# A change to a kernel

A Trainium2 kernel in raw Bass. Each change is traced through the code before it is run; then its result is given, and at the end why.

## The inputs

From the reference program:

~~~python
kernel_name = 'mk_perceiver_d1_seqx_r2_09b28c'
~~~

The reference program's inputs, by name, type and shape:

~~~text
x: float32 [8, 128, 512]
ctx_1024: float32 [8, 2048, 512]
L0_xattn_Wq: float32 [512, 512]
L0_xattn_Wk: float32 [512, 512]
L0_xattn_Wv: float32 [512, 512]
L0_xattn_Wo: float32 [512, 512]
L0_xattn_bo: float32 [512]
L0_attn_wq: float32 [512, 1024]
L0_attn_wk_down: float32 [512, 64]
L0_attn_wv_down: float32 [512, 64]
L0_attn_wk_up: float32 [32, 128]
L0_attn_wv_up: float32 [32, 128]
L0_attn_wo: float32 [1024, 512]
L0_ffn_Wg: float32 [512, 8]
L0_ffn_Wu: float32 [8, 512, 1024]
L0_ffn_Wd: float32 [8, 1024, 512]
L0_ffn_W1: float32 [512, 1024]
L0_ffn_W2: float32 [1024, 512]
~~~

## The kernel

This version passes the check below. Parts that the changes do not touch are left out, as marked.

~~~python
from contextlib import ExitStack
import concourse.bass as bass
from concourse import mybir
F32 = mybir.dt.float32
F32R = mybir.dt.float32r
U32 = mybir.dt.uint32
ALU = mybir.AluOpType
ACT = mybir.ActivationFunctionType
AX_X = mybir.AxisListType.X
P = 128
EPS = 1e-5
B, T, D = 8, 128, 512
M = 2048
XH, XD = 8, 64
SH, SKV, SD, LAT = 8, 2, 128, 32
REP = SH // SKV
E, F = 8, 1024
MAX_TILES = B * T // P + (2 * B * T - E) // P + E
ROWS = MAX_TILES + 2
DC = D // P
PAIRS = XH // 2
QT = 512
NQ = M // QT
MT = M // P
X_SCALE = XD ** -0.5
S_SCALE = SD ** -0.5
AHEAD = 1
CH = 8
EARLY = 4
TOKEN, WEIGHT, WIDE = D, D + 1, D + 2
def weight_chunk(up, down, i):
    if i < DC:
        return up[:, i, :]
    return down[:, 2 * (i - DC):2 * (i - DC) + 2, :].rearrange("p f n -> p (f n)")
def weight_source(up_ap, down_ap, i):
    if i < DC:
        return up_ap[i * P:(i + 1) * P, :]
    return down_ap[2 * (i - DC) * P:2 * (i - DC + 1) * P, :].rearrange("(f p) n -> p f n", p=P)
def raw_chunk(raw_u, raw_d, i):
    if i < DC:
        return raw_u[:, i, :]
    return raw_d[:, 2 * (i - DC):2 * (i - DC) + 2, :]
def cross_attention(nc, x_ap, ctx_ap, wq_ap, wk_ap, wv_ap, wxo_ap, q_dram, o_dram, rows_dram, wxo, wxo_in):
    with ExitStack() as ctx:
        def sb(name, shape, dt):
            return ctx.enter_context(nc.sbuf_tensor(name, shape, dt))
        def sem(name):
            return ctx.enter_context(nc.semaphore(name))
        wk = sb("wk", [P, 2, DC, D], F32R)
        wv = sb("wv", [P, 2, DC, D], F32R)
        stage = sb("stage", [P, 2, 2, QT], F32)
        ctx_h = sb("ctx_h", [P, 2, DC, QT], F32R)
        ctx_l = sb("ctx_l", [P, 2, DC, QT], F32R)
        kT = sb("kT", [P, 2, PAIRS, M], F32R)
        vt = sb("vt", [P, MT, D], F32)
        qa = sb("qa", [P, XH, T], F32R)
        qb = sb("qb", [P, XH, T], F32R)
        probs = sb("probs", [P, 2, M], F32)
        pT = sb("pT", [P, 2, MT, P], F32)
        on = sb("on", [P, PAIRS, P], F32)
        ident = sb("ident", [P, P], F32)
        one = sb("one", [P, 1], F32)
        mhalf = sb("mhalf", [P, 1], F32)
# ... lines 64 to 79 left out
        ps_s = ctx.enter_context(nc.psum_tensor("ps_s", [P, 4, 512], F32))
        ps_t = ctx.enter_context(nc.psum_tensor("ps_t", [P, 3, 4, P], F32))
        ps_o = ctx.enter_context(nc.psum_tensor("ps_o", [P, PAIRS, P], F32))
# ... lines 83 to 106 left out
        raw_in = [sem("raw_in0"), sem("raw_in1")]
        hi_done = sem("hi_done")
        split_done = sem("split_done")
# ... lines 110 to 127 left out
        o_stored = sem("o_stored")
        HB = B // 2
        HT = HB * T
        ZB = 4
        LB = NQ * DC // 2
        GQ = PAIRS + QT // P
        GB = NQ * GQ
        block = ctx.enter_context(nc.Block())
        @block.sync
        def _(sp):
            def load_ctx(b, k, slot):
                sp.dma_start(stage[:, slot], ctx_ap[bass.ds(b, 1), k // 2, :, 2 * (k % 2):2 * (k % 2) + 2, :]
                             .rearrange("o p c m -> (o p) c m")).then_inc(raw_in[slot], 16)
            def load_weight(raw, ap, i, count):
                sp.dma_start(raw[:, 2 * i:2 * i + 2, :], ap[2 * i * P:(2 * i + 2) * P, :].rearrange("(c p) n -> p c n", p=P)) \
                    .then_inc(count[i], 16)
            for i in range(2):
                load_weight(wk_raw, wk_ap, i, wk_in)
                load_ctx(0, i, i)
            for i in range(2):
                load_weight(wv_raw, wv_ap, i, wv_in)
            sp.dma_start(x_all[:, 0:HB], x_ap[0:HB].rearrange("b t d -> t b d")).then_inc(x_in[0], 16)
            for k in range(2, 4):
                sp.wait_ge(first_split, k - 1)
                load_ctx(0, k, k % 2)
            sp.dma_start(wq, wq_ap.rearrange("(c p) n -> p c n", p=P)).then_inc(wq_in, 16)
            sp.dma_start(x_all[:, HB:B], x_ap[HB:B].rearrange("b t d -> t b d")).then_inc(x_in[1], 16)
            sp.wait_ge(zero_ok, 2)
            for b in range(B):
                for k in range(LB):
                    if b or k >= 4:
                        sp.wait_ge(split_done, b * LB + (k - 1))
                        load_ctx(b, k, k % 2)
                for n in range(B * T // P + (b - 1) * ZB, min(B * T // P + b * ZB, ROWS)) if b else ():
                    sp.dma_start(rows_dram[n], blank).then_inc(zeroed, 16)
            sp.wait_ge(zeroed, 16 * (ROWS - B * T // P))
            sp.dma_start(wxo[:, :, :], wxo_ap.rearrange("(c p) n -> p c n", p=P)).then_inc(wxo_in, 16)
            sp.wait_ge(wxo_in, 16)
        @block.gpsimd
        def _(pool):
            for count in (s_done, exp_done, pT_even, pT_odd, r_copied, on_done, o_stored):
                pool.sem_inc(count, AHEAD)
            pool.sem_inc(split_done, 2)
            pool.memset(one[:, :], 1.0).then_inc(ident_ok, 1)
            pool.memset(blank, 0.0).then_inc(zero_ok, 1)
            pool.wait_ge(zero_ok, 1)
            pool.memset(blank[:, TOKEN:TOKEN + 1], float(B * T)).then_inc(zero_ok, 1)
            pool.memset(mhalf[:, :], -0.5).then_inc(ident_ok, 1)
            pool.memset(ident[:, :], 0.0).then_inc(ident_ok, 1)
            pool.wait_ge(ident_ok, 3)
            pool.affine_select(out=ident[:, :], in_=ident[:, :], compare_op=ALU.not_equal, fill=1.0, base=0,
                               pattern=[[-1, P]], channel_multiplier=1).then_inc(ident_ok, 1)
            pool.wait_ge(ident_ok, 4)
            def split(hi, lo, raw, done, before):
                nc.gpsimd.tensor_tensor(hi, raw, one[:, 0:1].unsqueeze(2).broadcast_to([P, 2, QT]),
                                        ALU.mult).then_inc(hi_done, 1)
                pool.wait_ge(hi_done, before + 1)
                nc.gpsimd.tensor_tensor(lo, raw, hi, ALU.subtract).then_inc(done, 1)
            def split_ctx(b, k):
                g, c = k // 2, 2 * (k % 2)
                if c == 0:
                    pool.wait_ge(proj_done, b * GB + GQ * (g + 1))
                pool.wait_ge(raw_in[k % 2], b * (16 * LB // 2) + 16 * (k // 2 + 1))
                split(ctx_h[:, g % 2, c:c + 2, :], ctx_l[:, g % 2, c:c + 2, :], stage[:, k % 2], split_done, b * LB + k)
            def root(half):
                pool.wait_ge(bn_done, (2 * HB + 1) * (half + 1))
                seqs = slice(half * HB, (half + 1) * HB)
                nc.gpsimd.tensor_tensor(rstd[:, seqs], rstd[:, seqs], mhalf[:, :].broadcast_to([P, HB]), ALU.pow) \
                    .then_inc(rstd_done, 1)
            for i in range(2):
                pool.wait_ge(wv_in[i], 16)
                split(wv[:, 0, 2 * i:2 * i + 2, :], wv[:, 1, 2 * i:2 * i + 2, :], wv_raw[:, 2 * i:2 * i + 2, :], wv_split, i)
            split_ctx(0, 2)
            root(0)
            split_ctx(0, 3)
            root(1)
            for k in range(4, LB):
                split_ctx(0, k)
            for b in range(1, B):
                for k in range(LB):
                    split_ctx(b, k)
# ... lines 209 to 239 left out
            def arrive_first(c):
                if c % 2 == 0:
                    pe.wait_ge(wk_split, c // 2 + 1)
                    pe.wait_ge(first_split, c // 2 + 1)
# ... lines 244 to 339 left out
        def _(act):
# ... lines 341 to 366 left out
            def batch(b, opening):
                def exps(h):
                    act.wait_ge(nmax_done, b * XH + (h + 1))
                    for j in range(2):
                        nc.scalar.activation(probs[:, h % 2, j * 1024:(j + 1) * 1024], ps_s[:, 2 * j:2 * j + 2, :],
                                             ACT.Exp, bias=nmax[:, h:h + 1], scale=X_SCALE,
                                             accum_out=rsum[:, h, j:j + 1]).then_inc(exp_done, 1)
                if not opening:
                    act.wait_ge(s_done, AHEAD + b * (2 * XH))
                    load_queries(b)
                for g in range(NQ):
                    half = g - 1 if opening and 1 <= g <= 2 else None
                    if opening and g == NQ - 1:
                        act.wait_ge(q_stored, 16 * 4)
                        load_queries(b)
                    keys = slice(g * QT, (g + 1) * QT)
                    for p in range(PAIRS):
                        act.wait_ge(proj_done, b * GB + (GQ * (g + 2) + p + 1))
                        nc.scalar.activation(kT[0:XD, 0, p, keys], ps_s[0:XD, p, :], ACT.Copy)
                        nc.scalar.activation(kT[XD:P, 1, p, keys], ps_s[XD:P, p, :], ACT.Copy).then_inc(k_hi, 1)
                        if half is not None and p >= 2:
                            query_hi(half * PAIRS + p - 2)
                    for t in range(4):
                        if g == NQ - 1 and t == 3:
                            exps(0)
                        act.wait_ge(proj_done, b * GB + (GQ * (g + 2) + PAIRS + t + 1))
                        nc.scalar.activation(vt[:, 4 * g + t, :], ps_v[:, t % 2, :], ACT.Copy).then_inc(v_copied, 1)
                        if half is not None and t < 2:
                            query_hi(half * PAIRS + t + 2)
                    if half is not None:
                        store_queries(half)
                def copy_odd(p):
                    for j in range(4):
                        act.wait_ge(t_done, b * (4 * XH) + (4 * (2 * p + 1) + j + 1))
                        nc.scalar.activation(pT[:, 1, 4 * j:4 * j + 4, :], ps_t[:, (4 * (2 * p + 1) + j) % 3, :, :], ACT.Copy) \
                            .then_inc(pT_odd, 1)
                for p in range(PAIRS):
                    if p:
                        copy_odd(p - 1)
                        exps(2 * p)
                    exps(2 * p + 1)
                copy_odd(PAIRS - 1)
                act.wait_ge(on_done, AHEAD + b + 1)
                act.dma_start(o_dram[bass.ds(b, 1)].rearrange("o p h t -> (o p) h t"), on[:, :, :]) \
                    .then_inc(o_stored, 16)
            for b in range(B):
                batch(b, b == 0)
            act.wait_ge(o_stored, AHEAD + 16 * B)
        @block.vector
        def _(dve):
            for i in range(2):
# ... lines 418 to 424 left out
            def statistics(half):
# ... lines 426 to 430 left out
                for i, n in enumerate(seqs):
                    dve.wait_ge(bn_done, before + i + 1)
                    nc.vector.bn_aggr(mv[:, n, :], stats[:, n, :]).then_inc(bn_done, 1)
                dve.wait_ge(bn_done, before + 2 * HB)
                nc.vector.tensor_scalar(rstd[:, half * HB:(half + 1) * HB], mv[:, half * HB:(half + 1) * HB, 1], EPS,
                                        None, ALU.add).then_inc(bn_done, 1)
# ... lines 437 to 453 left out
            def batch(b, opening):
                for g in range(NQ):
                    half = g - 1 if opening and 1 <= g <= 2 else None
                    keys = slice(g * QT, (g + 1) * QT)
                    if opening and g == 0:
                        statistics(0)
                    for p in range(PAIRS):
                        dve.wait_ge(k_hi, b * (NQ * PAIRS) + (PAIRS * g + p + 1))
                        nc.vector.tensor_tensor(kT[XD:P, 0, p, keys], ps_s[0:XD, p, :], kT[0:XD, 0, p, keys],
                                                ALU.subtract)
                        nc.vector.tensor_tensor(kT[0:XD, 1, p, keys], ps_s[XD:P, p, :], kT[XD:P, 1, p, keys],
                                                ALU.subtract).then_inc(k_lo, 1)
                        if half is not None:
                            if p < 2:
                                copy_xT(half * HB + 2 * p)
                                copy_xT(half * HB + 2 * p + 1)
                            else:
                                query_low(half * PAIRS + p - 2)
                    if half is not None:
                        query_low(half * PAIRS + 2)
                        query_low(half * PAIRS + 3)
                    if opening and g == 0:
                        normalise(0)
                        statistics(1)
                    if opening and g == 1:
                        normalise(1)
                def maxes(h):
                    for j in range(2):
                        dve.wait_ge(s_done, AHEAD + b * (2 * XH) + (2 * h + j + 1))
                        nc.vector.tensor_reduce(smax[:, h, j:j + 1], ps_s[:, 2 * j:2 * j + 2, :]
                                                .rearrange("p a n -> p (a n)"), AX_X, ALU.max).then_inc(max_done, 1)
                    dve.wait_ge(max_done, b * (2 * XH) + 2 * (h + 1))
                    nc.vector.tensor_scalar(nmax[:, h:h + 1], smax[:, h, 0:1], smax[:, h, 1:2], -X_SCALE,
                                            ALU.max, ALU.mult).then_inc(nmax_done, 1)
                def copy_even(p):
                    for j in range(4):
                        dve.wait_ge(t_done, b * (4 * XH) + (4 * (2 * p) + j + 1))
                        nc.vector.tensor_copy(pT[:, 0, 4 * j:4 * j + 4, :], ps_t[:, (4 * (2 * p) + j) % 3, :, :]).then_inc(pT_even, 1)
                for p in range(PAIRS):
                    maxes(2 * p)
                    maxes(2 * p + 1)
                    copy_even(p)
                dve.wait_ge(exp_done, AHEAD + (b + 1) * (2 * XH))
                nc.vector.tensor_tensor(rtot[:, :], rsum[:, :, 0], rsum[:, :, 1], ALU.add).then_inc(sum_done, 1)
                dve.wait_ge(sum_done, 2 * b + 1)
                nc.vector.reciprocal(rinv[:, :], rtot[:, :]).then_inc(sum_done, 1)
                dve.wait_ge(sum_done, 2 * b + 2)
                dve.wait_ge(o_stored, AHEAD + b * 16)
                nc.vector.tensor_copy(spread[:, :, :], rinv[:, :].unsqueeze(2).broadcast_to([P, XH, XD])) \
                    .then_inc(spread_done, 1)
                dve.wait_ge(r_done, b + 1)
                nc.vector.tensor_copy(on[:, :, :], ps_r).then_inc(r_copied, 1)
                dve.wait_ge(r_copied, b + (AHEAD + 1))
                nc.vector.tensor_tensor(on[:, :, :], ps_o[:, :, :], on[:, :, :], ALU.mult).then_inc(on_done, 1)
            for b in range(B):
                batch(b, b == 0)
def self_attention(nc, x_ap, bo_ap, wxo, wxo_in, wq_ap, wkd_ap, wvd_ap, wku_ap, wvu_ap, wo_ap, wg_ap, up_ap, down_ap,
                   o_dram, x2, xn3, logits, hu, hd, lu, ld, rowT_h, rowT_l, gT_h, gT_l, raw_in, hi_done, lo_done, one):
    with ExitStack() as ctx:
        def sb(name, shape, dt=F32):
            return ctx.enter_context(nc.sbuf_tensor(name, shape, dt))
        def sem(name):
            return ctx.enter_context(nc.semaphore(name))
        HB = B // 2
        RL = REP * LAT
        FC = F // P
        NH = F // 512
# ... lines 521 to 532 left out
        ident = sb("ident2", [P, P])
        ident_r = sb("ident2r", [P, P], F32R)
        mask = sb("mask", [P, P])
        mask_r = sb("mask_r", [P, REP, P], F32R)
        mhalf = sb("mhalf2", [P, 1])
        hold = sb("hold", [P, 1])
        o_in = sb("o_in", [P, B, PAIRS, P])
        xnT = sb("xnT", [P, B, DC, T])
        qlT = sb("qlT", [P, SKV, B * T])
        stats = sb("stats2", [P, 2, 6])
# ... lines 543 to 548 left out
        x3T = wqlT[:, :, :].rearrange("p a (c t) -> p a c t", c=DC)
        wqT = qlT[:, :, :].rearrange("p g (a n) -> p (g a) n", n=D)
        kl = wq[:, :, :].rearrange("p c (g n) -> p c g n", g=SKV)
        spent = o_in[:, :, :, :].rearrange("p s h t -> p (s h t)")
        sm = spent[:, 0:2048].rearrange("p (b g r t) -> p b g r t", b=2, g=SKV, r=REP)
        pT = spent[:, 2048:3072].rearrange("p (g r t) -> p g r t", g=SKV, r=REP)
        uT = spent[:, 3072:3328].rearrange("p (g t) -> p g t", g=SKV)
        vl = spent[:, 3328:3840].rearrange("p (s n) -> p s n", s=B)
        gelu_out = wxo[:, 2:4, :]
        def raw_part(i, flat=True):
            part = wxo[:, 2 * (i % 2):2 * (i % 2) + 2, :]
            return part.rearrange("p f n -> p (f n)") if flat or i < DC else part
        banks = [ctx.enter_context(nc.psum_tensor(f"bank{i}", [P, 512], F32)) for i in range(8)]
        ORDER = []
        def fills(name, i):
            ORDER.append((name, i))
# ... lines 565 to 605 left out
        PLACE = {}
# ... lines 607 to 611 left out
        def bank(name):
            return banks[PLACE[name][0]][:, :]
        def await_filled(eng, name):
            i, n = PLACE[name]
            eng.wait_ge(filled[i], n + 1)
        def await_copied(eng, name):
            i, n = PLACE[name]
            eng.wait_ge(copied[i], n + 1)
        def await_empty(eng, name):
            i, n = PLACE[name]
            if n:
                eng.wait_ge(copied[i], n)
        def fill(mm, name):
            assert PLACE[name][1] == len(seen[PLACE[name][0]])
            seen[PLACE[name][0]].append(name)
            mm.then_inc(filled[PLACE[name][0]], 1)
        def copy(ins, name):
            ins.then_inc(copied[PLACE[name][0]], 1)
# ... lines 630 to 634 left out
        wg_in = sem("wg_in")
        consts = sem("consts")
        rounded = sem("rounded")
        o_got = [sem("o_got0"), sem("o_got1"), sem("o_got2")]
        x_got = [sem("x_got0"), sem("x_got1")]
        xb_done = sem("xb_done")
        kl_zero = sem("kl_zero")
# ... lines 642 to 654 left out
        def _(sp):
            sp.dma_start(bo[:, :], bo_ap.rearrange("(a n) -> a n", a=1).broadcast_to([P, D])).then_inc(bo_in, 16)
            for i, ap in enumerate((wku_ap, wvu_ap)):
                sp.dma_start(wup[:, i, :], ap).then_inc(wup_in, 16)
            sp.wait_ge(x_got[1], 16)
            sp.dma_start(wq[:, :, :], wq_ap.rearrange("(c p) n -> p c n", p=P)).then_inc(wq_in, 16)
            for w, ap in ((wkd, wkd_ap), (wvd, wvd_ap)):
                sp.dma_start(w[:, :, :], ap.rearrange("(c p) n -> p c n", p=P)).then_inc(wkv_in, 16)
            sp.dma_start(wo[:, :, :], wo_ap.rearrange("(c p) n -> p c n", p=P)).then_inc(wo_in, 16)
            sp.dma_start(wg[:, :, :], wg_ap.rearrange("(c p) n -> p c n", p=P)).then_inc(wg_in, 16)
            for i in range(CH):
                if i == 0:
                    await_filled(sp, f"out{B - 1}")
                if i >= 2:
                    sp.wait_ge(lo_done, i - 1)
                sp.dma_start(raw_part(i, False), weight_source(up_ap[0], down_ap[0], i)) \
                    .then_inc(raw_in[i], 16)
            for i in range(CH):
                sp.wait_ge(raw_in[i], 16)
        @block.gpsimd
        def _(pool):
            pool.memset(mhalf[:, :], -0.5).then_inc(consts, 1)
            pool.memset(ident[:, :], 0.0).then_inc(consts, 1)
            pool.memset(mask[:, :], 0.0).then_inc(consts, 1)
            pool.memset(one[:, :], 1.0).then_inc(one_set, 1)
            pool.wait_ge(consts, 3)
            pool.affine_select(out=ident[:, :], in_=ident[:, :], compare_op=ALU.not_equal, fill=1.0, base=0,
                               pattern=[[-1, P]], channel_multiplier=1).then_inc(consts, 1)
            pool.affine_select(out=mask[:, :], in_=mask[:, :], compare_op=ALU.is_ge, fill=-(2.0 ** 100), base=0,
                               pattern=[[-1, P]], channel_multiplier=1).then_inc(consts, 1)
            pool.wait_ge(bo_in, 16)
            for s in range(B):
                pool.wait_ge(x_got[s // HB], 16)
                nc.gpsimd.tensor_tensor(x2[:, s, :], x2[:, s, :], bo[:, :], ALU.add).then_inc(xb_done, 1)
                pool.wait_ge(var_done, s + 1)
                nc.gpsimd.tensor_tensor(rstd[:, s % 2, :], rstd[:, s % 2, :], mhalf[:, :], ALU.pow) \
                    .then_inc(rstd_done, 1)
            await_filled(pool, f"wqT{SH - 1}")
            pool.memset(kl, 0.0).then_inc(kl_zero, 1)
            pool.wait_ge(one_set, 1)
            def split(i):
                pool.wait_ge(raw_in[i], 16)
                nc.gpsimd.tensor_tensor(weight_chunk(hu, hd, i), raw_part(i),
                                        one[:, 0:1].broadcast_to([P, F]), ALU.mult).then_inc(hi_done, 1)
                pool.wait_ge(hi_done, i + 1)
                nc.gpsimd.tensor_tensor(weight_chunk(lu, ld, i), raw_part(i), weight_chunk(hu, hd, i),
                                        ALU.subtract).then_inc(lo_done, 1)
            for i in range(CH - 2):
                split(i)
            for s in range(B):
                pool.wait_ge(var_done, s + (B + 1))
                nc.gpsimd.tensor_tensor(rstd[:, s % 2, :], rstd[:, s % 2, :], mhalf[:, :], ALU.pow).then_inc(rstd_done, 1)
                if s < 2:
                    split(CH - 2 + s)
        @block.tensor
        def _(pe):
            def accumulate(out, pieces):
                for c, (w, m) in enumerate(pieces):
                    mm = nc.tensor.matmul(out, w, m, start=(c == 0), stop=(c == len(pieces) - 1))
                return mm
            def transpose_all(name, tiles):
                for c, tile in enumerate(tiles):
                    mm = nc.tensor.transpose(bank(name)[:, c * P:(c + 1) * P], tile, ident[:, :])
                fill(mm, name)
            def cross_out(s):
                name = f"out{s}"
                pe.wait_ge(o_got[0 if s == 0 else 1 if s < HB else 2], 16)
                await_empty(pe, name)
                fill(accumulate(bank(name), [(o_in[:, s, p, :], wxo[:, p, :]) for p in range(PAIRS)]), name)
            def turn_norm(name, s, wait):
                await_empty(pe, name)
                pe.wait_ge(xn_done, wait)
                transpose_all(name, [xn3[:, s, c * P:(c + 1) * P] for c in range(DC)])
# ... lines 728 to 734 left out
            def turn_query_weight(h):
                await_empty(pe, f"wqT{h}")
                transpose_all(f"wqT{h}", [wq[:, c, h * SD:(h + 1) * SD] for c in range(DC)])
# ... lines 738 to 746 left out
            def turn_folded(g):
                await_empty(pe, f"wql{g}")
                await_copied(pe, f"wqlT{g}")
                transpose_all(f"wql{g}", [wqlT[:, g, c * P:(c + 1) * P] for c in range(DC)])
# ... lines 751 to 756 left out
            def normed(half, c):
                return xnT[:, half * HB:(half + 1) * HB, c, :]
# ... lines 759 to 803 left out
            def self_out(s):
                await_empty(pe, f"wo{s}")
                await_copied(pe, f"u{s}")
                fill(accumulate(bank(f"wo{s}"), [(uT[:, g, :], wol[:, g, :]) for g in range(SKV)]), f"wo{s}")
# ... lines 808 to 918 left out
        def _(act):
# ... lines 920 to 937 left out
            def exps(s):
                par = s % 2
                for g in range(SKV):
                    act.wait_ge(nmx_done, s * SKV + (g + 1))
                    for r in range(REP):
                        ins = nc.scalar.activation(sm[:, par, g, r, :], bank(f"sc{s}{g}")[:, r * T:(r + 1) * T],
                                                   ACT.Exp, bias=nmx[:, par, g, r:r + 1], scale=S_SCALE,
                                                   accum_out=sums[:, par, g, r:r + 1])
                    copy(ins, f"sc{s}{g}")
            for n, (a, b) in enumerate(((0, 1), (1, HB), (HB, B))):
                act.dma_start(o_in[:, a:b], o_dram[a:b].rearrange("s p h t -> p s h t")).then_inc(o_got[n], 16)
                if n < 2:
                    seqs = slice(n * HB, (n + 1) * HB)
                    act.dma_start(x2[:, seqs, :], x_ap[seqs].rearrange("s t d -> t s d")).then_inc(x_got[n], 16)
            act.wait_ge(consts, 5)
            nc.scalar.activation(ident_r[:, :], ident[:, :], ACT.Copy).then_inc(rounded, 1)
            nc.scalar.activation(mask_r[:, :, :], mask[:, :].unsqueeze(1).broadcast_to([P, REP, P]), ACT.Copy) \
                .then_inc(rounded, 1)
# ... lines 956 to 959 left out
            for c in range(DC):
                nc.scalar.activation(wkd4[:, c].rearrange("p g (r l) -> p g r l", r=REP),
                                     wkd[:, c, :].rearrange("p (g l) -> p g l", g=SKV).unsqueeze(2)
                                     .broadcast_to([P, SKV, REP, LAT]), ACT.Copy).then_inc(wkd4_done, 1)
            take("wqT0", wqT[:, 0, :])
            take(f"xT{B - 1}", xnT[:, B - 1])
# ... lines 966 to 1010 left out
            def link(ins):
                steps[0] += 1
                ins.then_inc(dve_step, 1)
                dve.wait_ge(dve_step, steps[0])
# ... lines 1015 to 1085 left out
                    copy(nc.vector.tensor_tensor(x2[:, late, :], bank(f"dn{late}"), x2[:, late, :], ALU.add), f"dn{late}")
                await_filled(dve, f"lg{s}")
                copy(nc.vector.tensor_copy(logits[:, s, :], bank(f"lg{s}")[:, 0:E]), f"lg{s}")
def experts(nc, room, up_ap, down_ap, out_ap, rows_dram, x2, xn3, logits, hu0, hd0, lu0, ld0,
            rowT_h, rowT_l, gT_h, gT_l, raw_in, hi_done, lo_done):
    with ExitStack() as ctx:
        def sb(name, shape, dt=F32):
            return ctx.enter_context(nc.sbuf_tensor(name, shape, dt))
        def sem(name):
            return ctx.enter_context(nc.semaphore(name))
        FC = F // P
        NT = B * T // P
        NH = F // 512
        hu = [hu0, sb("hu1", [P, DC, F], F32R)]
        hd = [hd0, sb("hd1", [P, FC, D], F32R)]
        lu = [lu0, sb("lu1", [P, DC, F], F32R)]
        ld = [ld0, sb("ld1", [P, FC, D], F32R)]
        raw_u = sb("raw_u", [P, DC, F])
        raw_d = sb("raw_d", [P, FC, D])
        ident = sb("ident3", [P, P])
        before = sb("before", [P, P])
        ones = sb("ones3", [P, P])
        row = sb("row", [P, WIDE])
        y, g = room[:, 1, :], room[:, 2:4, :]
        token = sb("token", [P, NT])
# ... lines 1111 to 1133 left out
        up_ps = ctx.enter_context(nc.psum_tensor("up_ps", [P, NH, 512], F32))
        gT_ps = ctx.enter_context(nc.psum_tensor("gT_ps", [P, NH, 4, P], F32))
        down_ps = ctx.enter_context(nc.psum_tensor("down_ps", [P, D], F32))
        rowT_ps = ctx.enter_context(nc.psum_tensor("rowT_ps", [P, DC, P], F32))
        rank_ps = ctx.enter_context(nc.psum_tensor("rank_ps", [P, NT, E], F32, ))
        total_ps = ctx.enter_context(nc.psum_tensor("total_ps", [P, 512], F32))
# ... lines 1140 to 1160 left out
        added = sem("added")
        out_stored = sem("out_stored")
        block = ctx.enter_context(nc.Block())
        def bounds(eng, e):
            lo = eng.value_load(first_i[0:1, bass.ds(e, 1)], min_val=NT, max_val=MAX_TILES)
            hi = eng.value_load(first_i[0:1, bass.ds(e + 1, 1)], min_val=NT + 1, max_val=MAX_TILES)
            return lo, hi
        @block.sync
        def _(sp):
            def load_raw(s):
                for i in range(CH):
                    sp.wait_ge(lo_done, CH * (s - 1) + i + 1)
                    sp.dma_start(raw_chunk(raw_u, raw_d, i), weight_source(up_ap[s], down_ap[s], i)) \
                        .then_inc(raw_in[i], 16)
            def store_out(t):
                sp.wait_ge(y_copied, t + (AHEAD + 1))
                sp.dma_start(out_ap[t], x2[:, t, :]).then_inc(out_stored, 16)
            load_raw(1)
            for t in range(NT - 2):
                store_out(t)
            load_raw(2)
            for t in range(NT - 2, NT):
                store_out(t)
            for s in range(3, E + 1):
                load_raw(s)
            sp.wait_ge(out_stored, 16 * NT)
        @block.gpsimd
        def _(pool):
            pool.memset(ident[:, :], 0.0).then_inc(consts, 1)
            pool.memset(before[:, :], 0.0).then_inc(consts, 1)
            pool.memset(ones[:, :], 1.0).then_inc(consts, 1)
            pool.memset(hold[:, :], 0.0).then_inc(consts, 1)
            pool.iota(token[:, :], pattern=[[P, NT]], base=0, channel_multiplier=1,
                      allow_small_or_imprecise_dtypes=True).then_inc(consts, 1)
            pool.iota(iota[:, :], pattern=[[1, E]], base=0, channel_multiplier=0,
                      allow_small_or_imprecise_dtypes=True).then_inc(consts, 1)
            pool.iota(thr[:, :], pattern=[[P, NT - 1]], base=P, channel_multiplier=0,
                      allow_small_or_imprecise_dtypes=True).then_inc(consts, 1)
            pool.wait_ge(consts, 7)
            pool.affine_select(out=ident[:, :], in_=ident[:, :], compare_op=ALU.not_equal, fill=1.0, base=0,
                               pattern=[[-1, P]], channel_multiplier=1).then_inc(consts, 1)
            pool.affine_select(out=before[:, :], in_=before[:, :], compare_op=ALU.is_ge, fill=1.0, base=0,
                               pattern=[[-1, P]], channel_multiplier=1).then_inc(consts, 1)
            def weights_rest(s, chunks):
                for i in chunks:
                    pool.wait_ge(hi_done, s * CH + (i + 1))
                    nc.gpsimd.tensor_tensor(weight_chunk(lu[s % 2], ld[s % 2], i), weight_chunk(raw_u, raw_d, i),
                                            weight_chunk(hu[s % 2], hd[s % 2], i), ALU.subtract).then_inc(lo_done, 1)
            def add_rows(t):
                pool.wait_ge(y_copied, t + (AHEAD + 1))
                nc.gpsimd.tensor_tensor(hold[:, bass.ds(t, 1)], hold[:, 0:1], hold[:, 0:1], ALU.add)
                pool.indirect_dma_start(
                    out=out_ap.rearrange("b t d -> (b t) d"),
                    out_offset=bass.IndirectOffsetOnAxis(
                        ap=target[:, :], axis=0),
                    in_=y[:, :], in_offset=None, bounds_check=B * T - 1, oob_is_err=False,
                    compute_op=ALU.add).then_inc(added, 16)
            pool.wait_ge(tags_set, 1)
            pool.wait_ge(slots_done, 1)
            for k in range(2):
                if k:
                    pool.wait_ge(added, 16 * NT)
                    nc.gpsimd.tensor_copy(xn3[:, :, WEIGHT], weight[:, :, 1]).then_inc(second_set, 1)
                    pool.wait_ge(second_set, 1)
                for t in range(NT):
                    pool.indirect_dma_start(
                        out=rows_dram.rearrange("n p d -> (n p) d"),
                        out_offset=bass.IndirectOffsetOnAxis(ap=slot_i[:, k, t:t + 1], axis=0),
                        in_=xn3[:, t, :], in_offset=None).then_inc(added, 16)
            pool.wait_ge(firsts_done, 1)
            pool.wait_ge(out_stored, 16 * NT)
            for e in range(E):
                lo, hi = bounds(pool, e)
                if e + 2 <= E:
                    weights_rest(e + 2, range(DC))
                add_rows(lo)
                if e + 2 <= E:
                    weights_rest(e + 2, range(DC, CH))
                with pool.Fori(lo + 1, hi) as t:
                    add_rows(t)
            end = pool.value_load(first_i[0:1, E:E + 1], min_val=NT, max_val=MAX_TILES)
            pool.wait_ge(row_in, end * 16 + 32)
            pool.wait_ge(added, end * 16 + NT * 16)
            nc.gpsimd.tensor_tensor(hold[:, 1:2], hold[:, 0:1], hold[:, 0:1], ALU.add)
# ... lines 1245 to 1325 left out
        def _(act):
            def load_row(n):
                act.dma_start(row[:, :], rows_dram[bass.ds(n, 1)].rearrange("o p d -> (o p) d")).then_inc(row_in, 16)
            def await_tags(n):
                act.wait_ge(tag_taken, n + 1)
            def round_row(n):
                act.wait_ge(rowT_done, n + 1)
                nc.scalar.activation(rowT_h[:, :, :], rowT_ps[:, :, :], ACT.Copy).then_inc(rowTh_done, 1)
            def round_weights(s, first):
                for i in range(CH):
                    act.wait_ge(raw_in[i], 16 * (s + 1))
                    if i == DC and first is not None:
                        act.wait_ge(down_done, first)
                    nc.scalar.activation(weight_chunk(hu[s % 2], hd[s % 2], i), weight_chunk(raw_u, raw_d, i), ACT.Copy) \
                        .then_inc(hi_done, 1)
            def tile(t, before_load=None):
                for n in range(NH):
                    act.wait_ge(up_done, t * 2 + (n + 1))
                    nc.scalar.activation(g[:, n, :], up_ps[:, n, :], ACT.Gelu).then_inc(gelu_done, 1)
                for n in range(NH):
                    act.wait_ge(gT_done, t * 2 + (n + 1))
                    nc.scalar.activation(gT_h[:, 4 * n:4 * n + 4, :], gT_ps[:, n], ACT.Copy).then_inc(gTh_done, 1)
                round_row(t + 1)
                if before_load:
                    before_load()
                if not isinstance(t, int) or t + 1 >= NT:
                    await_tags(t + 1)
                if not isinstance(t, int) or t + 2 >= NT:
                    load_row(t + 2)
            act.sem_inc(rowTh_done, EARLY + AHEAD)
            act.sem_inc(gelu_done, 2 * EARLY)
            act.sem_inc(gTh_done, 2 * EARLY)
            act.sem_inc(row_in, 16 * NT)
            act.wait_ge(route, 2)
            nc.scalar.activation(probs[:, :, :], probs[:, :, :], ACT.Exp).then_inc(e_done, 1)
            round_row(EARLY)
            tile(EARLY)
            round_weights(1, None)
            for t in range(EARLY + 1, NT - 2):
                tile(t)
            tile(NT - 2, lambda: act.wait_ge(added, 16 * 2 * NT))
            tile(NT - 1)
            act.wait_ge(firsts_done, 1)
            for e in range(E):
                if e + 2 <= E:
                    round_weights(e + 2, act.value_load(first_i[0:1, e:e + 1], min_val=NT, max_val=MAX_TILES))
                with act.Fori(*bounds(act, e)) as t:
                    tile(t)
        @block.vector
        def _(dve):
            steps = [0]
            def link(ins):
                steps[0] += 1
                ins.then_inc(route, 1)
                dve.wait_ge(route, steps[0])
            def row_rest(n):
                dve.wait_ge(rowTh_done, n + (AHEAD + 1))
                nc.vector.tensor_tensor(rowT_l[:, :, :], rowT_ps[:, :, :], rowT_h[:, :, :], ALU.subtract) \
                    .then_inc(rowTl_done, 1)
            def take_tags(n):
                nc.vector.tensor_copy(tag[:, bass.ds(n, 1), 0:1].rearrange("p o w -> p (o w)"), row[:, TOKEN:TOKEN + 1])
                nc.vector.tensor_copy(tag[:, bass.ds(n, 1), 1:2].rearrange("p o w -> p (o w)"), row[:, WEIGHT:WIDE]) \
                    .then_inc(tag_taken, 1)
            def hidden_rest(t):
                for n in range(NH):
                    dve.wait_ge(gTh_done, t * 2 + (n + 1))
                    nc.vector.tensor_tensor(gT_l[:, 4 * n:4 * n + 4, :], gT_ps[:, n], gT_h[:, 4 * n:4 * n + 4, :],
                                            ALU.subtract).then_inc(gTl_done, 1)
# ... lines 1394 to 1397 left out
            def spread(ap):
                return ap.unsqueeze(2).broadcast_to([P, NT, E])
# ... lines 1400 to 1452 left out
            for t in range(EARLY + 1, NT):
                if t < EARLY + 3:
                    for i in range(DC * (t - EARLY - 1), DC * (t - EARLY)):
                        dve.wait_ge(hi_done, CH + i + 1)
                        nc.vector.tensor_tensor(weight_chunk(lu[1], ld[1], i), weight_chunk(raw_u, raw_d, i),
                                                weight_chunk(hu[1], hd[1], i), ALU.subtract).then_inc(lo_done, 1)
                hidden_rest(t)
                row_rest(t + 1)
# ... lines 1461 to 1477 left out
def perceiver_block(nc, x, ctx_t, xq, xk, xv, xo, xbo, sq, skd, svd, sku, svu, so, gate, up, down, out):
    q_dram = nc.dram_tensor("q_scratch", (2, PAIRS, P, B * T), F32, kind="Internal").ap()
    o_dram = nc.dram_tensor("o_scratch", (B, P, PAIRS, T), F32, kind="Internal").ap()
    rows_dram = nc.dram_tensor("rows_scratch", (ROWS, P, WIDE), F32, kind="Internal").ap()
    with ExitStack() as ctx:
        wxo = ctx.enter_context(nc.sbuf_tensor("wxo", [P, PAIRS, D], F32))
        wxo_in = ctx.enter_context(nc.semaphore("wxo_in"))
        cross_attention(nc, x, ctx_t, xq, xk, xv, xo, q_dram, o_dram, rows_dram, wxo, wxo_in)
        x2 = ctx.enter_context(nc.sbuf_tensor("x2", [P, B, D], F32))
        xn3 = ctx.enter_context(nc.sbuf_tensor("xn3", [P, B, WIDE], F32))
        logits = ctx.enter_context(nc.sbuf_tensor("logits", [P, B, E], F32))
        hu = ctx.enter_context(nc.sbuf_tensor("hu0", [P, DC, F], F32R))
        hd = ctx.enter_context(nc.sbuf_tensor("hd0", [P, F // P, D], F32R))
        lu = ctx.enter_context(nc.sbuf_tensor("lu0", [P, DC, F], F32R))
        ld = ctx.enter_context(nc.sbuf_tensor("ld0", [P, F // P, D], F32R))
        rowT_h = ctx.enter_context(nc.sbuf_tensor("rowT_h", [P, DC, P], F32R))
        rowT_l = ctx.enter_context(nc.sbuf_tensor("rowT_l", [P, DC, P], F32R))
        gT_h = ctx.enter_context(nc.sbuf_tensor("gT_h", [P, F // P, P], F32R))
        gT_l = ctx.enter_context(nc.sbuf_tensor("gT_l", [P, F // P, P], F32R))
        one = ctx.enter_context(nc.sbuf_tensor("one2", [P, 1], F32))
        raw_in = [ctx.enter_context(nc.semaphore(f"raw_in_w{i}")) for i in range(CH)]
        hi_done = ctx.enter_context(nc.semaphore("hi_done_w"))
        lo_done = ctx.enter_context(nc.semaphore("lo_done_w"))
        self_attention(nc, x, xbo, wxo, wxo_in, sq, skd, svd, sku, svu, so, gate, up, down, o_dram,
                       x2, xn3, logits, hu, hd, lu, ld, rowT_h, rowT_l, gT_h, gT_l, raw_in, hi_done, lo_done, one)
        experts(nc, wxo, up, down, out, rows_dram, x2, xn3, logits, hu, hd, lu, ld,
                rowT_h, rowT_l, gT_h, gT_l, raw_in, hi_done, lo_done)
def kernel(**inputs):
    import numpy as _np
    import concourse.bacc as _bacc
    from concourse import mybir as _mybir
    from concourse.bass_utils import run_bass_kernel_spmd as _run
    a = {k: _np.asarray(v) for k, v in inputs.items()}
    ctx_t = a["ctx_1024"].reshape(B, NQ, QT, DC, P).transpose(0, 1, 4, 3, 2)
    laid = [
        ("x", a["x"]), ("ctx", ctx_t), ("xq", a["L0_xattn_Wq"]), ("xk", a["L0_xattn_Wk"]),
        ("xv", a["L0_xattn_Wv"]), ("xo", a["L0_xattn_Wo"]), ("xbo", a["L0_xattn_bo"]),
        ("sq", a["L0_attn_wq"]), ("skd", a["L0_attn_wk_down"]), ("svd", a["L0_attn_wv_down"]),
        ("sku", a["L0_attn_wk_up"]), ("svu", a["L0_attn_wv_up"]), ("so", a["L0_attn_wo"]),
        ("gate", a["L0_ffn_Wg"]),
        ("up", _np.concatenate([a["L0_ffn_W1"][None], a["L0_ffn_Wu"]])),
        ("down", _np.concatenate([a["L0_ffn_W2"][None], a["L0_ffn_Wd"]])),
    ]
    nc = _bacc.Bacc("TRN2", target_bir_lowering=False, num_devices=1, dynamic_dma_scratch_size=4096)
    arrays, args = {}, []
    for name, v in laid:
        v = _np.ascontiguousarray(v)
        arrays[f"in_{name}_dram"] = v
        args.append(nc.dram_tensor(f"in_{name}_dram", v.shape, _mybir.dt.from_np(v.dtype), kind="ExternalInput").ap())
    args.append(nc.dram_tensor("out_0_dram", (B, T, D), _mybir.dt.float32, kind="ExternalOutput").ap())
    perceiver_block(nc, *args)
    r = _run(nc, [arrays], core_ids=[0])
    return r.results[0]["out_0_dram"]
~~~

## The check

Each version is built for the chip and then run in the instruction-level simulator with its race detector on. The run must end, and the outputs must be finite and agree with the reference within bounds. A version can fail by a data race, a semaphore race, a deadlock, NaN or inf, wrong values, a read of memory that it has not written, or a refusal by the build. The simulator fills memory that was never written with NaN and refuses most reads of bytes that still belong to an earlier tile. The race detector takes semaphore waits and drains, with what follows from them, as order. Queue order serves between TensorE's matmuls and transposes, except in the row-tile case below; on another engine it does not order a compute instruction's write after an earlier compute instruction's read, whatever the distance. It also counts as data races, when nothing orders them, two engines on one PSUM bank and 32-partition quadrant, reads included; two matmuls from different row tiles of one tiling mode into one bank and quadrant; and two Pool instructions in which different Q7 cores both read or both write the same 16 partitions, the cores being counted from each operand's start partition. A wait on an engine's compute instruction covers its earlier compute instructions. Most reads of SBUF or PSUM bytes last written under another tensor's name are refused, padding included.

## Change 1, to the kernel above

~~~diff
--- before.py
+++ after.py
@@ -36,11 +36,8 @@
     if i < DC:
         return up_ap[i * P:(i + 1) * P, :]
     return down_ap[2 * (i - DC) * P:2 * (i - DC + 1) * P, :].rearrange("(f p) n -> p f n", p=P)
-def raw_chunk(raw_u, raw_d, i):
-    if i < DC:
-        return raw_u[:, i, :]
-    return raw_d[:, 2 * (i - DC):2 * (i - DC) + 2, :]
-def cross_attention(nc, x_ap, ctx_ap, wq_ap, wk_ap, wv_ap, wxo_ap, q_dram, o_dram, rows_dram, wxo, wxo_in):
+def cross_attention(nc, x_ap, ctx_ap, wq_ap, wk_ap, wv_ap, wxo_ap, q_dram, o_dram, rows_dram, wxo, wxo_in, stage, on,
+                    o_early):
     with ExitStack() as ctx:
         def sb(name, shape, dt):
             return ctx.enter_context(nc.sbuf_tensor(name, shape, dt))
@@ -48,7 +45,6 @@
             return ctx.enter_context(nc.semaphore(name))
         wk = sb("wk", [P, 2, DC, D], F32R)
         wv = sb("wv", [P, 2, DC, D], F32R)
-        stage = sb("stage", [P, 2, 2, QT], F32)
         ctx_h = sb("ctx_h", [P, 2, DC, QT], F32R)
         ctx_l = sb("ctx_l", [P, 2, DC, QT], F32R)
         kT = sb("kT", [P, 2, PAIRS, M], F32R)
@@ -57,7 +53,6 @@
         qb = sb("qb", [P, XH, T], F32R)
         probs = sb("probs", [P, 2, M], F32)
         pT = sb("pT", [P, 2, MT, P], F32)
-        on = sb("on", [P, PAIRS, P], F32)
         ident = sb("ident", [P, P], F32)
         one = sb("one", [P, 1], F32)
         mhalf = sb("mhalf", [P, 1], F32)
@@ -162,6 +157,10 @@
                     sp.dma_start(rows_dram[n], blank).then_inc(zeroed, 16)
             sp.wait_ge(zeroed, 16 * (ROWS - B * T // P))
             sp.dma_start(wxo[:, :, :], wxo_ap.rearrange("(c p) n -> p c n", p=P)).then_inc(wxo_in, 16)
+            sp.wait_ge(split_done, 2 + B * LB)
+            sp.wait_ge(o_stored, AHEAD + 16 * HB)
+            sp.dma_start(stage[:, :, :, :].rearrange("p a c n -> p (a c) n"),
+                         o_dram[0:HB].rearrange("s p h t -> p s (h t)")).then_inc(o_early, 16)
             sp.wait_ge(wxo_in, 16)
         @block.gpsimd
         def _(pool):
@@ -407,11 +406,12 @@
                     exps(2 * p + 1)
                 copy_odd(PAIRS - 1)
                 act.wait_ge(on_done, AHEAD + b + 1)
-                act.dma_start(o_dram[bass.ds(b, 1)].rearrange("o p h t -> (o p) h t"), on[:, :, :]) \
-                    .then_inc(o_stored, 16)
+                if b < B - 1:
+                    act.dma_start(o_dram[bass.ds(b, 1)].rearrange("o p h t -> (o p) h t"), on[:, :, :]) \
+                        .then_inc(o_stored, 16)
             for b in range(B):
                 batch(b, b == 0)
-            act.wait_ge(o_stored, AHEAD + 16 * B)
+            act.wait_ge(o_stored, AHEAD + 16 * (B - 1))
         @block.vector
         def _(dve):
             for i in range(2):
@@ -508,7 +508,7 @@
             for b in range(B):
                 batch(b, b == 0)
 def self_attention(nc, x_ap, bo_ap, wxo, wxo_in, wq_ap, wkd_ap, wvd_ap, wku_ap, wvu_ap, wo_ap, wg_ap, up_ap, down_ap,
-                   o_dram, x2, xn3, logits, hu, hd, lu, ld, rowT_h, rowT_l, gT_h, gT_l, raw_in, hi_done, lo_done, one):
+                   o_dram, o_early, stage, on, x2, xn3, logits, hu, hd, lu, ld, rowT_h, rowT_l, gT_h, gT_l, raw_in, hi_done, lo_done, one):
     with ExitStack() as ctx:
         def sb(name, shape, dt=F32):
             return ctx.enter_context(nc.sbuf_tensor(name, shape, dt))
@@ -536,7 +536,8 @@
         mask_r = sb("mask_r", [P, REP, P], F32R)
         mhalf = sb("mhalf2", [P, 1])
         hold = sb("hold", [P, 1])
-        o_in = sb("o_in", [P, B, PAIRS, P])
+        o_mid = sb("o_mid", [P, B - HB - 1, PAIRS, P])
+        vl = sb("vl", [P, B, SKV * LAT])
         xnT = sb("xnT", [P, B, DC, T])
         qlT = sb("qlT", [P, SKV, B * T])
         stats = sb("stats2", [P, 2, 6])
@@ -549,11 +550,12 @@
         x3T = wqlT[:, :, :].rearrange("p a (c t) -> p a c t", c=DC)
         wqT = qlT[:, :, :].rearrange("p g (a n) -> p (g a) n", n=D)
         kl = wq[:, :, :].rearrange("p c (g n) -> p c g n", g=SKV)
-        spent = o_in[:, :, :, :].rearrange("p s h t -> p (s h t)")
-        sm = spent[:, 0:2048].rearrange("p (b g r t) -> p b g r t", b=2, g=SKV, r=REP)
-        pT = spent[:, 2048:3072].rearrange("p (g r t) -> p g r t", g=SKV, r=REP)
-        uT = spent[:, 3072:3328].rearrange("p (g t) -> p g t", g=SKV)
-        vl = spent[:, 3328:3840].rearrange("p (s n) -> p s n", s=B)
+        spent = stage[:, :, :, :].rearrange("p a c n -> p (a c n)")
+        o_first = spent.rearrange("p (s h t) -> p s h t", s=HB, h=PAIRS)
+        sm = spent.rearrange("p (b g r t) -> p b g r t", b=2, g=SKV, r=REP)
+        spent_mid = o_mid[:, :, :, :].rearrange("p s h t -> p (s h t)")
+        pT = spent_mid[:, 0:1024].rearrange("p (g r t) -> p g r t", g=SKV, r=REP)
+        uT = spent_mid[:, 1024:1280].rearrange("p (g t) -> p g t", g=SKV)
         gelu_out = wxo[:, 2:4, :]
         def raw_part(i, flat=True):
             part = wxo[:, 2 * (i % 2):2 * (i % 2) + 2, :]
@@ -635,7 +637,7 @@
         wg_in = sem("wg_in")
         consts = sem("consts")
         rounded = sem("rounded")
-        o_got = [sem("o_got0"), sem("o_got1"), sem("o_got2")]
+        o_got = sem("o_got")
         x_got = [sem("x_got0"), sem("x_got1")]
         xb_done = sem("xb_done")
         kl_zero = sem("kl_zero")
@@ -718,9 +720,11 @@
                 fill(mm, name)
             def cross_out(s):
                 name = f"out{s}"
-                pe.wait_ge(o_got[0 if s == 0 else 1 if s < HB else 2], 16)
+                if s < B - 1:
+                    pe.wait_ge(o_early if s < HB else o_got, 16)
+                rows = o_first[:, s] if s < HB else o_mid[:, s - HB] if s < B - 1 else on[:, :, :]
                 await_empty(pe, name)
-                fill(accumulate(bank(name), [(o_in[:, s, p, :], wxo[:, p, :]) for p in range(PAIRS)]), name)
+                fill(accumulate(bank(name), [(rows[:, p, :], wxo[:, p, :]) for p in range(PAIRS)]), name)
             def turn_norm(name, s, wait):
                 await_empty(pe, name)
                 pe.wait_ge(xn_done, wait)
@@ -944,11 +948,11 @@
                                                    ACT.Exp, bias=nmx[:, par, g, r:r + 1], scale=S_SCALE,
                                                    accum_out=sums[:, par, g, r:r + 1])
                     copy(ins, f"sc{s}{g}")
-            for n, (a, b) in enumerate(((0, 1), (1, HB), (HB, B))):
-                act.dma_start(o_in[:, a:b], o_dram[a:b].rearrange("s p h t -> p s h t")).then_inc(o_got[n], 16)
-                if n < 2:
-                    seqs = slice(n * HB, (n + 1) * HB)
-                    act.dma_start(x2[:, seqs, :], x_ap[seqs].rearrange("s t d -> t s d")).then_inc(x_got[n], 16)
+            for n in range(2):
+                seqs = slice(n * HB, (n + 1) * HB)
+                act.dma_start(x2[:, seqs, :], x_ap[seqs].rearrange("s t d -> t s d")).then_inc(x_got[n], 16)
+                if n == 0:
+                    act.dma_start(o_mid[:, :, :, :], o_dram[HB:B - 1].rearrange("s p h t -> p s h t")).then_inc(o_got, 16)
             act.wait_ge(consts, 5)
             nc.scalar.activation(ident_r[:, :], ident[:, :], ACT.Copy).then_inc(rounded, 1)
             nc.scalar.activation(mask_r[:, :, :], mask[:, :].unsqueeze(1).broadcast_to([P, REP, P]), ACT.Copy) \
@@ -1086,7 +1090,7 @@
                     copy(nc.vector.tensor_tensor(x2[:, late, :], bank(f"dn{late}"), x2[:, late, :], ALU.add), f"dn{late}")
                 await_filled(dve, f"lg{s}")
                 copy(nc.vector.tensor_copy(logits[:, s, :], bank(f"lg{s}")[:, 0:E]), f"lg{s}")
-def experts(nc, room, up_ap, down_ap, out_ap, rows_dram, x2, xn3, logits, hu0, hd0, lu0, ld0,
+def experts(nc, room, stage, on, up_ap, down_ap, out_ap, rows_dram, x2, xn3, logits, hu0, hd0, lu0, ld0,
             rowT_h, rowT_l, gT_h, gT_l, raw_in, hi_done, lo_done):
     with ExitStack() as ctx:
         def sb(name, shape, dt=F32):
@@ -1101,10 +1105,8 @@
         lu = [lu0, sb("lu1", [P, DC, F], F32R)]
         ld = [ld0, sb("ld1", [P, FC, D], F32R)]
         raw_u = sb("raw_u", [P, DC, F])
-        raw_d = sb("raw_d", [P, FC, D])
-        ident = sb("ident3", [P, P])
-        before = sb("before", [P, P])
-        ones = sb("ones3", [P, P])
+        raw_e = sb("raw_e", [P, FC // 2, D])
+        ident, before, ones = on[:, 0, :], on[:, 1, :], on[:, 2, :]
         row = sb("row", [P, WIDE])
         y, g = room[:, 1, :], room[:, 2:4, :]
         token = sb("token", [P, NT])
@@ -1161,6 +1163,11 @@
         added = sem("added")
         out_stored = sem("out_stored")
         block = ctx.enter_context(nc.Block())
+        def raw_part(i, flat=True):
+            if i < DC:
+                return raw_u[:, i, :]
+            part = stage[:, i - DC] if i < DC + 2 else raw_e[:, 2 * (i - DC - 2):2 * (i - DC - 1), :]
+            return part.rearrange("p f n -> p (f n)") if flat else part
         def bounds(eng, e):
             lo = eng.value_load(first_i[0:1, bass.ds(e, 1)], min_val=NT, max_val=MAX_TILES)
             hi = eng.value_load(first_i[0:1, bass.ds(e + 1, 1)], min_val=NT + 1, max_val=MAX_TILES)
@@ -1170,7 +1177,7 @@
             def load_raw(s):
                 for i in range(CH):
                     sp.wait_ge(lo_done, CH * (s - 1) + i + 1)
-                    sp.dma_start(raw_chunk(raw_u, raw_d, i), weight_source(up_ap[s], down_ap[s], i)) \
+                    sp.dma_start(raw_part(i, False), weight_source(up_ap[s], down_ap[s], i)) \
                         .then_inc(raw_in[i], 16)
             def store_out(t):
                 sp.wait_ge(y_copied, t + (AHEAD + 1))
@@ -1204,7 +1211,7 @@
             def weights_rest(s, chunks):
                 for i in chunks:
                     pool.wait_ge(hi_done, s * CH + (i + 1))
-                    nc.gpsimd.tensor_tensor(weight_chunk(lu[s % 2], ld[s % 2], i), weight_chunk(raw_u, raw_d, i),
+                    nc.gpsimd.tensor_tensor(weight_chunk(lu[s % 2], ld[s % 2], i), raw_part(i),
                                             weight_chunk(hu[s % 2], hd[s % 2], i), ALU.subtract).then_inc(lo_done, 1)
             def add_rows(t):
                 pool.wait_ge(y_copied, t + (AHEAD + 1))
@@ -1336,7 +1343,7 @@
                     act.wait_ge(raw_in[i], 16 * (s + 1))
                     if i == DC and first is not None:
                         act.wait_ge(down_done, first)
-                    nc.scalar.activation(weight_chunk(hu[s % 2], hd[s % 2], i), weight_chunk(raw_u, raw_d, i), ACT.Copy) \
+                    nc.scalar.activation(weight_chunk(hu[s % 2], hd[s % 2], i), raw_part(i), ACT.Copy) \
                         .then_inc(hi_done, 1)
             def tile(t, before_load=None):
                 for n in range(NH):
@@ -1454,7 +1461,7 @@
                 if t < EARLY + 3:
                     for i in range(DC * (t - EARLY - 1), DC * (t - EARLY)):
                         dve.wait_ge(hi_done, CH + i + 1)
-                        nc.vector.tensor_tensor(weight_chunk(lu[1], ld[1], i), weight_chunk(raw_u, raw_d, i),
+                        nc.vector.tensor_tensor(weight_chunk(lu[1], ld[1], i), raw_part(i),
                                                 weight_chunk(hu[1], hd[1], i), ALU.subtract).then_inc(lo_done, 1)
                 hidden_rest(t)
                 row_rest(t + 1)
@@ -1482,7 +1489,10 @@
     with ExitStack() as ctx:
         wxo = ctx.enter_context(nc.sbuf_tensor("wxo", [P, PAIRS, D], F32))
         wxo_in = ctx.enter_context(nc.semaphore("wxo_in"))
-        cross_attention(nc, x, ctx_t, xq, xk, xv, xo, q_dram, o_dram, rows_dram, wxo, wxo_in)
+        stage = ctx.enter_context(nc.sbuf_tensor("stage", [P, 2, 2, QT], F32))
+        on = ctx.enter_context(nc.sbuf_tensor("on", [P, PAIRS, P], F32))
+        o_early = ctx.enter_context(nc.semaphore("o_early"))
+        cross_attention(nc, x, ctx_t, xq, xk, xv, xo, q_dram, o_dram, rows_dram, wxo, wxo_in, stage, on, o_early)
         x2 = ctx.enter_context(nc.sbuf_tensor("x2", [P, B, D], F32))
         xn3 = ctx.enter_context(nc.sbuf_tensor("xn3", [P, B, WIDE], F32))
         logits = ctx.enter_context(nc.sbuf_tensor("logits", [P, B, E], F32))
@@ -1499,8 +1509,8 @@
         hi_done = ctx.enter_context(nc.semaphore("hi_done_w"))
         lo_done = ctx.enter_context(nc.semaphore("lo_done_w"))
         self_attention(nc, x, xbo, wxo, wxo_in, sq, skd, svd, sku, svu, so, gate, up, down, o_dram,
-                       x2, xn3, logits, hu, hd, lu, ld, rowT_h, rowT_l, gT_h, gT_l, raw_in, hi_done, lo_done, one)
-        experts(nc, wxo, up, down, out, rows_dram, x2, xn3, logits, hu, hd, lu, ld,
+                       o_early, stage, on, x2, xn3, logits, hu, hd, lu, ld, rowT_h, rowT_l, gT_h, gT_l, raw_in, hi_done, lo_done, one)
+        experts(nc, wxo, stage, on, up, down, out, rows_dram, x2, xn3, logits, hu, hd, lu, ld,
                 rowT_h, rowT_l, gT_h, gT_l, raw_in, hi_done, lo_done)
 def kernel(**inputs):
     import numpy as _np
~~~

### Trace

1. The diff, hunk by hunk.
 - `raw_chunk` is removed. `cross_attention` gains the parameters `stage`, `on` and `o_early`.
 - `stage` and `on` leave the cross scope and become outer tensors.
 - SP in cross attention gains two waits (`split_done`, `o_stored`) and one DMA from `o_dram` into `stage`, which increments `o_early`.
 - ACT stores `on` only for b < 7, and its final wait drops to AHEAD + 16*7.
 - `self_attention` loses `o_in` and gains `o_mid` [P,3,4,128] and its own `vl` [P,8,64]. `sm` and `o_first` lie in `stage`; `pT` and `uT` lie in `o_mid`.
 - `o_got` becomes one semaphore. `cross_out` takes its rows from `stage`, `o_mid` or `on`.
 - The ACT loads are reordered.
 - `experts` gets `raw_e` instead of `raw_d`, puts `ident`, `before` and `ones` in `on`, and gains a local `raw_part`. Four call sites change.
 - `perceiver_block` allocates `stage`, `on` and `o_early`, and passes them on.

2. Constants: NQ = 2048/512 = 4, DC = 4, LB = 4*4//2 = 8, B = 8, HB = 4. The new wait `sp.wait_ge(split_done, 2 + B * LB)` therefore asks for 66.

3. What increments `split_done`? Pool runs `pool.sem_inc(split_done, 2)` once. Each `split_ctx` call passes `split_done` as `done`, which gives one increment per call from `nc.gpsimd.tensor_tensor(lo, raw, hi, ALU.subtract).then_inc(done, 1)`. The calls are `split_ctx(0, 2)`, `split_ctx(0, 3)`, then `for k in range(4, LB)` (4 calls), then b = 1..7 with 8 each (56 calls). That is 6 + 56 = 62 calls, so the final value is 2 + 62 = 64.

4. Could the left-out lines add two more, for chunks 0 and 1 of batch 0? Those chunks are counted on another semaphore: SP waits `first_split, k - 1` before reloading slots for k = 2 and 3, and PE waits `first_split, c // 2 + 1`. The initial increment of 2 stands in for these two chunks. The existing load waits test this reading. The load for b=0, k=4 reuses slot 0, whose last user is chunk 2, and waits for 0*8 + 3 = 3. With the seed of 2, chunk 2's split brings the count to 3, exactly right. A middle trip, b=3, k=5: global chunk 29, wait 24 + 4 = 28. Slot 1's last chunk is 27, and after chunk j the count is j + 1 = 28. The last trip, b=7, k=7: chunk 63 waits for 62, which chunk 61 provides.

5. If hidden code also incremented `split_done` twice, the count would reach 4 before chunk 2 was split. The wait for 3 would then let the load of chunk 4 overwrite `stage[:, 0]` under Pool's read, a race in a version that passes. The printed numbers therefore fix the total at 64. Completion of the last chunk, j = 63, is count 64 = B * LB; the seed is already inside that number. The added "2 +" counts it twice.

6. Does anything after this change the count? The wait comes after all of SP's loads, so Pool can finish every split, reach 64 and leave its stream. Nothing printed increments further. SP stays at 64 < 66 for ever. Behind it sit the `o_early` DMA and `sp.wait_ge(wxo_in, 16)`. The cross block never ends on SP, and the kernel does not reach `self_attention`. This happens on every schedule.

7. Does the second new wait hold? `o_stored` gets AHEAD = 1, then 16 per store. `sp.wait_ge(o_stored, AHEAD + 16 * HB)` is 65, the value after batches 0..3. DVE waits `o_stored, AHEAD + b * 16` before `spread` and `on` are rewritten, so a later store cannot start before an earlier one has landed in full. Two stores cannot mix their increments towards 65. ACT's final 1 + 112 = 113 matches seven stores.

8. Shapes of the new DMA: `stage` as "p (a c) n" is [128, 4, 512]; the source "s p h t -> p s (h t)" is [128, 4, 512]. Both are F32, in DRAM and SBUF, and legal from SP.

9. Who writes `on` before PE reads it for s = 7? DVE's last multiply increments `on_done`, and ACT waits `act.wait_ge(on_done, AHEAD + b + 1)` at b = 7 before its block ends. The bytes keep the name `on`. No wait for the data in `on` appears in `cross_out` for s = 7; the order comes from the end of the block. The first `experts` writes into `on` follow another block.

10. `o_first` covers 4*4*128 = 2048 floats, and so does `sm` at 2*2*4*128 = 2048. `o_mid` has 3*512 = 1536 floats; `pT` takes 0:1024 and `uT` 1024:1280, inside it. `vl` now has its own 512 floats; its writes lie in left-out lines and cannot be followed. PE's reads of `o_first` come before the scores whose exponentials ACT writes to `sm`; the scores code is left out, but the fill and `nmx_done` waits carry such a chain.

11. Semaphore `o_got` is used by one DMA, of 16, and PE waits for 16. The three cases (s < 4: `o_early`; 4..6: `o_got`; 7: none) select indices 0..3, 0..2 and `on`, all in bounds.

12. `raw_part` in `experts`: i = 4, 5 give `stage[:, 0]` and `stage[:, 1]`, each [P,2,512]; i = 6, 7 give `raw_e` 0:2 and 2:4 of 4. The flat form is [P,1024], equal to `weight_chunk`. The load waits on `lo_done` and `raw_in` are unchanged per chunk, so the reuse distance is the same.

13. Space per partition: cross attention is unchanged, as both tensors only move outwards. Self attention gives up 16 KiB and takes 6 + 2 + 8 + 2 = 18 KiB, a growth of 2 KiB. Experts gives up 16 + 1.5 KiB and takes 8 + 8 + 2 KiB, a growth of 0.5 KiB. The totals cannot be formed from the printed lines, so a refusal for space stays possible but has no support.

14. Weighing: the one certain fault is in the first block, the wait for 66 on a semaphore that stops at 64. It is met before any use of the moved buffers in later blocks, and the accesses printed before it are ordered. The forecast is a hang on SP, found as a deadlock.

Verdict before the run: it deadlocks (chance of passing: 3 in 100).

### Result

The version deadlocked.

~~~text
DeadlockException: Deadlock detected!
simulate(): machine quiescent with 5 timeline(s) still parked — deadlock:
  The program has branches, so an instruction said to be still to come may never run.
  Core 0: SP is stuck at I-214 (EventSemaphore, just before kernel.py:162): split_done (Sem128) is 64 and must be >= 66. Everything found on this core that adds to it has run; PL I-528 (TensorTensor, kernel.py:184) is the last in program order.
  Core 0: PE is stuck at I-9755 (EventSemaphore, just before kernel.py:715): barrier_Pool_Activation_PE_DVE_SP_release (Sem97) is 0 and must be >= 1. PL I-9762 (EventSemaphore, just before kernel.py:678) would add 4, but comes 1 instruction after I-9761, where PL is stuck; 2 more instructions would add to it.
  Core 0: DVE is stuck at I-9757 (EventSemaphore, just before kernel.py:1032): barrier_Pool_Activation_PE_DVE_SP_release (Sem97) is 0 and must be >= 1. PL I-9762 (EventSemaphore, just before kernel.py:678) would add 4, but comes 1 instruction after I-9761, where PL is stuck; 2 more instructions would add to it.
  Core 0: ACT is stuck at I-9753 (EventSemaphore, just before kernel.py:953): barrier_Pool_Activation_PE_DVE_SP_release (Sem97) is 0 and must be >= 1. PL I-9762 (EventSemaphore, just before kernel.py:678) would add 4, but comes 1 instruction after I-9761, where PL is stuck; 2 more instructions would add to it.
  ... the rest is left out
~~~

## Trying a fix

Steps 3 to 6 found this fault: SP's `sp.wait_ge(split_done, 2 + B * LB)` asks for 66, while the message leaves `split_done` at 64 with every adder run, Pool's tensor_tensor at I-528 last in program order. The repair must ask for `B * LB`, the seed of 2 included.

~~~diff
--- before.py
+++ after.py
@@ -158,5 +158,5 @@
             sp.wait_ge(zeroed, 16 * (ROWS - B * T // P))
             sp.dma_start(wxo[:, :, :], wxo_ap.rearrange("(c p) n -> p c n", p=P)).then_inc(wxo_in, 16)
-            sp.wait_ge(split_done, 2 + B * LB)
+            sp.wait_ge(split_done, B * LB)
             sp.wait_ge(o_stored, AHEAD + 16 * HB)
             sp.dma_start(stage[:, :, :, :].rearrange("p a c n -> p (a c) n"),
~~~

The last split of batch 7 brings `split_done` to 64, so SP passes only once Pool has finished reading `stage`. The `o_stored` wait for 65 covers the four rows that the new DMA reads, and PE waits for `o_early`. What remains is what the deadlock hid: the new homes of `sm`, `pT`, `uT` and `vl`, the use of `on` in the later blocks, and left-out lines. The layouts match the old ones closely, so passing is likely. Chance of passing: 88 in 100.

The patched version passed the check.

The run confirms that SP gets past the wait and that the rest of the change passes the check with it; the patched version was not run on a chip. The patch cures the fault: 64 is the count of the last split, so this wait asks for neither less nor more of the splits than the `o_early` DMA needs. It gives up no part of the change, and the printed lines show no second place to mend.

## Why change 1 failed

A `wait_ge` above the final count of a semaphore that is only ever incremented is never met; the rule follows from the code's arithmetic. Before the change SP's highest wait on `split_done` was 62, for the last load, and `o_in` was filled in the next block, so in the printed lines SP had no wait for the last split. The Trainium skill's page on debugging hangs names unsatisfiable semaphore waits as a cause of hangs, so a chip would hang too (not run).

The trace in hindsight. The forecast was right, and steps 3 to 6 decided it. Steps 4 and 5 inferred from the load waits that the left-out lines add nothing more to `split_done`, and the message confirms that total. Step 10 rested on left-out lines for the writers of `vl` and for the scores before `sm`, and step 13 could not form the space totals. The patched version keeps all the other edits, so in the check the new layout fits and the moved reads of `stage`, `o_mid` and `on` raise no objection. What a chip does with them is not run.

To carry over. When a wait for the last increment is added to a semaphore that is seeded by `sem_inc`, add the seed and every increment up to the end, and check whether the seed already stands for uncounted early trips.
